# DLRM field-pair bilinear interactions followed by a three-layer top network

A Trainium2 kernel in raw Bass, and a series of changes to it. Each change is traced through the code, then its result is given.

Sixteen small-table fields are looked up by one-hot matmuls: VectorE and ScalarE build the one-hots, PE picks the upper bf16 halves and lower bytes into PSUM, and ScalarE rebuilds the fp32 values in `xt`. The other 24 fields are gathered from DRAM by GpSimd and transposed into `xt` by VectorE. For each of 49 units PE multiplies pair matrices into three rotating double-bank slots of `y_ps`, VectorE multiplies the result by the partner embeddings into `prod`, and PE sums those products into `z_ps`, which is copied block by block into `z_t`. Blocks 1 to 5 of layer 1 are accumulated through `t_ps`, ScalarE and GpSimd while the units run; blocks 0 and 6, then layers 2 and 3 follow at the end. All engines are ordered by counting semaphores such as `y_done`, `prod_done`, `sum_done` and `z_out`.

## The inputs

The reference program's inputs, by name, type and shape:

~~~text
dense_ctx: float32 [512, 16]
ids: int32 [512, 40]
tbl_0: float32 [12500, 32]
tbl_1: float32 [1000, 32]
tbl_2: float32 [12500, 32]
tbl_3: float32 [1000, 32]
tbl_4: float32 [12500, 32]
tbl_5: float32 [1000, 32]
tbl_6: float32 [1250, 32]
tbl_7: float32 [12500, 32]
tbl_8: float32 [1250, 32]
tbl_9: float32 [1000, 32]
tbl_10: float32 [1250, 32]
tbl_11: float32 [125000, 32]
tbl_12: float32 [12500, 32]
tbl_13: float32 [1250, 32]
tbl_14: float32 [125000, 32]
tbl_15: float32 [12500, 32]
tbl_16: float32 [12500, 32]
tbl_17: float32 [1000, 32]
tbl_18: float32 [1250, 32]
tbl_19: float32 [1000, 32]
tbl_20: float32 [12500, 32]
tbl_21: float32 [1000, 32]
tbl_22: float32 [12500, 32]
tbl_23: float32 [1000, 32]
tbl_24: float32 [1000, 32]
tbl_25: float32 [1250, 32]
tbl_26: float32 [12500, 32]
tbl_27: float32 [1250, 32]
tbl_28: float32 [1250, 32]
tbl_29: float32 [1000, 32]
tbl_30: float32 [125000, 32]
tbl_31: float32 [125000, 32]
tbl_32: float32 [12500, 32]
tbl_33: float32 [12500, 32]
tbl_34: float32 [1250, 32]
tbl_35: float32 [125000, 32]
tbl_36: float32 [125000, 32]
tbl_37: float32 [1250, 32]
tbl_38: float32 [1000, 32]
tbl_39: float32 [1250, 32]
W_top1: float32 [796, 512]
b_top1: float32 [512]
W_top2: float32 [512, 256]
b_top2: float32 [256]
W_top3: float32 [256, 1]
L0_rec_bilinear_matrices: float32 [780, 32, 32]
~~~

## The kernel

This version passes the check below.

~~~python
from contextlib import ExitStack
import numpy as np
import concourse.bass as bass
from concourse import mybir
F32 = mybir.dt.float32
I32 = mybir.dt.int32
I16 = mybir.dt.int16
U16 = mybir.dt.uint16
U8 = mybir.dt.uint8
BF16 = mybir.dt.bfloat16
ALU = mybir.AluOpType
ACT = mybir.ActivationFunctionType
P = 128
BATCH, FIELDS, DIM, DENSE = 512, 40, 32, 16
BT = BATCH // P
G = P // DIM
GROUPS = FIELDS // G
COUPLES = GROUPS // 2
SPLIT = (5, 0)
UNITS = GROUPS * GROUPS // 2 - 1
PER_BLOCK = DIM // G
BLOCKS = -(-UNITS // PER_BLOCK)
FIRST_UNITS = UNITS - (BLOCKS - 1) * PER_BLOCK
N1, N2 = 512, 256
M1, M2 = N1 // P, N2 // P
FIELD = [
    [1, 3, 5, 9], [17, 19, 21, 23], [0, 2, 4, 7], [6, 8, 10, 13], [12, 15, 16, 20],
    [18, 25, 27, 28], [22, 26, 32, 33], [11, 14, 30, 31], [35, 36, 24, 29], [38, 34, 37, 39],
]
HOT_POS = [0, 1, 3, 5]
HOT_ROWS = [8, 8, 10, 10]
HOTS = len(HOT_POS)
MAX_ROWS = max(HOT_ROWS)
ROUND = [(o, r) for o in range(HOTS) for r in range(HOT_ROWS[o])]
GATHER_POS = [t for t in range(GROUPS) if t not in HOT_POS]
GATHERS = len(GATHER_POS)
CHUNKS = BATCH // DIM
PICKED_FIRST = {2: (5, 4)}
UNIT = []
for c in range(COUPLES):
    UNIT += [(t, u) for t in PICKED_FIRST.get(c, (2 * c, 2 * c + 1)) for u in range(2 * c) if (t, u) != SPLIT]
    UNIT += [(2 * c, 2 * c), (2 * c + 1, 2 * c + 1)]
FREE_ROW = [1, 0, 1, 2, 3]
STARS = [
    [None, "a0 a2 a3 b0", "a0 a3 b0 b1", "a0 b0 b1 b2", "a0 b1 b2 b3", "a0 a1 b2 b3", "a0 a1 a2 b3", "a0 a1 a2 a3"],
    ["a1 a2 a3 b0", None, "a1 a3 b0 b1", "a1 b0 b1 b2", "a1 b1 b2 b3", "a0 a1 b2 b3", "a0 a1 a2 b3", "a0 a1 a2 a3"],
    ["a1 a2 a3 b0", "a2 a3 b0 b1", None, "a2 b0 b1 b2", "a2 b1 b2 b3", "a0 a2 b2 b3", "a0 a1 a2 b3", "a0 a1 a2 a3"],
    ["a3 b0 b1 b2", "a0 a3 b0 b1", "a0 a1 a3 b0", None, "a3 b1 b2 b3", "a2 a3 b2 b3", "a1 a2 a3 b3", "a0 a1 a2 a3"],
]
MIX_RING = 2
def leaves(g, s):
    star = STARS[FREE_ROW[g // 2]][G * (g % 2) + s]
    return star and [(g - g % 2 + "ab".index(v[0]), int(v[1])) for v in star.split()]
def mix_row(g, s):
    free = FREE_ROW[g // 2]
    return s - (s > free) if g % 2 == 0 else s
def mix_slot(g, s):
    return GROUPS + 3 * (g % (2 * MIX_RING)) + mix_row(g, s)
def partner(t, u, s):
    if t != u:
        return t
    if t % 2 == 0 and s == FREE_ROW[t // 2]:
        return SPLIT[0] if t > 0 else t
    if t % 2 == 1 and s == G - 1:
        return t ^ 1
    return mix_slot(t, s)
def moving(t, u, s):
    return SPLIT[1] if t == u and 0 < t and t % 2 == 0 and s == FREE_ROW[t // 2] else u
def place(t, u, s):
    return s ^ int(partner(t, u, s & ~1) > partner(t, u, s | 1))
def mix_pieces(g):
    pieces = []
    for s in range(G):
        if leaves(g, s) is None or (g % 2 == 1 and s == G - 1):
            continue
        for jj, (source, q) in enumerate(leaves(g, s)):
            if jj > 0 and pieces[-1][2] == source and pieces[-1][3] + pieces[-1][4] == q:
                pieces[-1][4] += 1
            else:
                pieces.append([mix_slot(g, s), jj, source, q, 1])
    return pieces
HEAD_AFTER = 2
REST_AFTER = 4
MATS_EARLY = 4
W1_EARLY = 5
Y_SLOTS = 3
PROD_UNITS = 4
LAG = 2
WARM = 14
HOT_RING = 6
UPPER_LEAD = 2
BY_SCALAR = {14: 0, 33: 1}
ONES_RING = 2
EARLY_UNIT = {31: 0, 34: 1, 36: 2}
LATE_SUMS = {2: [], **{k: [k - 3] for k in range(3, 10)}, 10: [7, 8]}
PIECE_RING = 2
HOT_BANK = [(0, 1), (2, 3), (4, 5), (6, 7)]
MAT_CHUNKS = [2, 2, 4, 4, 6, 6, 8, 8, 9]
MAT0 = [sum(MAT_CHUNKS[:c]) for c in range(len(MAT_CHUNKS) + 1)]
SEL_COLS = DIM - G
L1_HALF = BATCH // 2
L1_STEP = [(b, m) for b in range(1, BLOCKS - 1) for m in range(M1)]
LATE_SLOT = [(2 * UNITS - 3 + n) % Y_SLOTS for n in range(Y_SLOTS)]
LATE_BANK = [2 * LATE_SLOT[1], 2 * LATE_SLOT[1] + 1, 2 * LATE_SLOT[0], 2 * LATE_SLOT[0] + 1]
L2_BANK = [2 * LATE_SLOT[2], 2 * LATE_SLOT[2] + 1]
QUARTERS = 4
TURN_STEPS = [17, 23, 31, 39]
AFTER = {
    "l1": sorted([*(k for k in range(11, UNITS) if k - 1 not in TURN_STEPS), *TURN_STEPS, 45, 48]),
    "turn": [1, 10, 17, 23, 31, 39],
}
def place_of(k):
    if k < FIRST_UNITS:
        return 0, k
    b, r = divmod(k - FIRST_UNITS, PER_BLOCK)
    return b + 1, r
def last_unit(b):
    return FIRST_UNITS + b * PER_BLOCK - 1
def schedule():
    steps = []
    for k in range(UNITS + LAG):
        if k < UNITS:
            steps.append(("unit", k))
        for summed in LATE_SUMS.get(k, [k - LAG] if k >= LAG else []):
            steps.append(("sum", summed))
            b, r = place_of(summed)
            if summed == last_unit(b):
                steps.append(("z", b))
        steps += [("l1", n) for n, after in enumerate(AFTER["l1"]) if after == k]
    return steps
def picked(o):
    return sum(HOT_ROWS[:o + 1])
def first_round(o):
    return sum(HOT_ROWS[:o])
def bass_dlrm_tower(nc, ids, rows, hot_ids, numbers, negatives, hot_tables, dense, mats, w1, b1, w2, b2, w3, select, out):
    steps = schedule()
    def x_there(engine, t):
        if t in HOT_POS:
            engine.wait_ge(x_out, 2 * HOT_POS.index(t) + 2)
        else:
            engine.wait_ge(turned, GATHER_POS.index(t) + 1)
    vector_rounds = [j for j in range(len(ROUND)) if j not in BY_SCALAR]
    scalar_rounds = [j for j in range(len(ROUND)) if j in BY_SCALAR]
    with ExitStack() as ctx:
        def sb(name, shape, dt=F32):
            return ctx.enter_context(nc.sbuf_tensor(name, shape, dt))
        def ps(name, shape, dt=F32):
            return ctx.enter_context(nc.psum_tensor(name, shape, dt))
        def sem(name):
            return ctx.enter_context(nc.semaphore(name))
        ids_sb = sb("ids_sb", [P, 2, GATHERS * CHUNKS], I32)
        row = sb("row", [P, GATHERS * CHUNKS], I32)
        x_rows = sb("x_rows", [P, GATHERS, CHUNKS, DIM])
        xt = sb("xt", [P, GROUPS + 3 * 2 * MIX_RING, BATCH])
        m_sb = sb("m_sb", [P, UNITS, P])
        prod = sb("prod", [P, PROD_UNITS, G, BATCH])
        z_t = sb("z_t", [P, BLOCKS, BATCH])
        y = sb("y", [P, P])
        w2_sb = sb("w2_sb", [P, M1, N2])
        w3_sb = sb("w3_sb", [P, M2, DIM])
        b1_sb = sb("b1_sb", [P, M1])
        b2_sb = sb("b2_sb", [P, M2])
        sel = sb("sel", [P, SEL_COLS + DIM])
        hot_id = sb("hot_id", [P, HOTS, G * BATCH], I16)
        number = sb("number", [P, HOTS, MAX_ROWS])
        negative = sb("negative", [P, len(BY_SCALAR) + 1])
        hot = sb("hot", [P, HOT_RING, G, BATCH], BF16)
        table = sb("table", [P, HOTS, G, MAX_ROWS * DIM])
        plane = sb("plane", [P, PIECE_RING, 2, G, MAX_ROWS * DIM], BF16)
        layer_cols = hot_id[:].rearrange("p o c -> p (o c)").bitcast(F32)
        h1 = layer_cols[:, 0:M1 * BATCH].rearrange("p (m b) -> p m b", m=M1)
        h2 = layer_cols[:, M1 * BATCH:(M1 + M2) * BATCH].rearrange("p (c b) -> p c b", c=M2)
        weight_cols = table[:].rearrange("p o f c -> p (o f c)")
        w1_sb = weight_cols[:, 0:BLOCKS * N1].rearrange("p (b n) -> p b n", b=BLOCKS)
        hot_cols = hot[:].rearrange("p n f c -> p (n f c)").bitcast(F32)
        plane_cols = plane[:].rearrange("p n s f c -> p (n s f c)").bitcast(F32)
        row_cols = x_rows[:].rearrange("p g c d -> p (g c d)")
        part_sb = [None, None, hot_cols[:, 0:M1 * BATCH], hot_cols[:, M1 * BATCH:2 * M1 * BATCH], plane_cols[:, 0:M1 * BATCH],
                   row_cols[:, 0:M1 * BATCH]]
        part_free = [None, None, None, None, None, 4]
        def ones(j):
            if j in BY_SCALAR:
                n = 2 * (scalar_rounds.index(j) % ONES_RING)
                return z_t[:, 1 + n:3 + n, :].rearrange("p b c -> p (b c)").bitcast(BF16).rearrange(
                    "p (f c) -> p f c", f=G)
            return hot[:, vector_rounds.index(j) % HOT_RING, :, :]
        def upper(words):
            return words.bitcast(BF16).rearrange("p f (c two) -> p f c two", two=2)[:, :, :, 1]
        def low_byte(words, n):
            return words.bitcast(U8).rearrange("p f (c four) -> p f c four", four=4)[:, :, :, n]
        def halves(words, dt):
            return words.bitcast(dt).rearrange("p (b two) -> p b two", two=2)
        y_ps = ps("y_ps", [P, 2 * Y_SLOTS, BATCH])
        z_ps = ps("z_ps", [P, BATCH])
        t_ps = ps("t_ps", [P, BATCH])
        def hot_bank(o, which):
            n = HOT_BANK[o][which]
            return y_ps[:, n, :] if n < 2 * Y_SLOTS else (z_ps[:] if n == 2 * Y_SLOTS else t_ps[:])
        ids_in = sem("ids_in")
        cleared = sem("cleared")
        ones_half = sem("ones_half")
        ones_done = sem("ones_done")
        row_done = sem("row_done")
        number_in = sem("number_in")
        negative_in = sem("negative_in")
        hot_id_in = [sem(f"hot_id_in{o}") for o in range(HOTS)]
        table_in = [sem(f"table_in{o}") for o in range(HOTS)]
        sel_in = sem("sel_in")
        w1_in = sem("w1_in")
        w1_rest_in = sem("w1_rest_in")
        head_in = sem("head_in")
        w2_in = sem("w2_in")
        gathered = [sem(f"gathered{g}") for g in range(GATHERS)]
        mats_in = [sem(f"mats_in{c}") for c in range(len(MAT_CHUNKS))]
        plane_done = [sem(f"plane_done{o}") for o in range(HOTS)]
        hot_done = sem("hot_done")
        hot_used = sem("hot_used")
        turned = sem("turned")
        mixed = [sem(f"mixed{g}") for g in range(GROUPS)]
        part_done = sem("part_done")
        joined = sem("joined")
        x_out = sem("x_out")
        t_out = sem("t_out")
        y_done = sem("y_done")
        prod_done = sem("prod_done")
        sum_done = sem("sum_done")
        z_out = sem("z_out")
        spread = sem("spread")
        z_last = sem("z_last")
        l1_done = sem("l1_done")
        l1_added = sem("l1_added")
        l1_out = sem("l1_out")
        l2_done = sem("l2_done")
        l2_out = sem("l2_out")
        l3_done = sem("l3_done")
        y_out = sem("y_out")
        stored = sem("stored")
        block = ctx.enter_context(nc.Block())
        @block.gpsimd
        def _(pool):
            pool.wait_ge(ids_in, 16)
            nc.gpsimd.tensor_tensor(row[:], ids_sb[:, 0, :], ids_sb[:, 1, :], ALU.add).then_inc(row_done, 1)
            pool.wait_ge(row_done, 1)
            for g in range(GATHERS):
                for c in range(CHUNKS):
                    n = g * CHUNKS + c
                    pool.indirect_dma_start(out=x_rows[:, g, c, :], out_offset=None, in_=rows,
                                            in_offset=bass.IndirectOffsetOnAxis(ap=row[:, n:n + 1], axis=0)
                                            ).then_inc(gathered[g], 16)
            for n, (b, m) in enumerate(L1_STEP):
                if b > 1:
                    pool.wait_ge(t_out, n + 1)
                    if b > 2:
                        pool.wait_ge(joined, L1_STEP.index((b - 1, m)) - M1 + 1)
                    nc.gpsimd.tensor_tensor(h1[:, m, :], part_sb[b][:, m * BATCH:(m + 1) * BATCH], h1[:, m, :],
                                            ALU.add).then_inc(joined, 1)
        @block.sync
        def _(sp):
            def load_mats(c):
                sp.dma_start(m_sb[:, MAT0[c]:MAT0[c + 1], :], mats[:, MAT0[c]:MAT0[c + 1], :]).then_inc(mats_in[c], 16)
            def load_hot_ids(o):
                sp.dma_start(hot_id[:, o, :], hot_ids[:, o, :]).then_inc(hot_id_in[o], 16)
            def load_tables(o):
                cols = slice(0, HOT_ROWS[o] * DIM)
                sp.dma_start(table[:, o, :, cols], hot_tables[:, o, :, cols]).then_inc(table_in[o], 16)
            sp.dma_start(ids_sb[:], ids).then_inc(ids_in, 16)
            load_hot_ids(0)
            load_tables(0)
            load_hot_ids(1)
            load_tables(1)
            load_hot_ids(2)
            load_tables(2)
            load_hot_ids(3)
            load_tables(3)
            for c in range(MATS_EARLY):
                load_mats(c)
            sp.dma_start(b1_sb[:], b1).then_inc(head_in, 16)
            sp.dma_start(b2_sb[:], b2).then_inc(head_in, 16)
            sp.dma_start(w3_sb[:], w3).then_inc(head_in, 16)
            for g in range(GROUPS):
                if g == HEAD_AFTER:
                    sp.dma_start(w1_sb[:, 0:W1_EARLY, :], w1[:, 0:W1_EARLY, :]).then_inc(w1_in, 16)
                if g == REST_AFTER:
                    for c in range(MATS_EARLY, len(MAT_CHUNKS)):
                        load_mats(c)
                    sp.wait_ge(hot_used, len(ROUND))
                    sp.dma_start(w1_sb[:, W1_EARLY:, :], w1[:, W1_EARLY:, :]).then_inc(w1_rest_in, 16)
                    sp.dma_start(w2_sb[:], w2).then_inc(w2_in, 16)
                if g >= 2 * MIX_RING:
                    sp.wait_ge(prod_done, 2 * UNIT.index((g - 2 * MIX_RING, g - 2 * MIX_RING)) + 2)
                x_there(sp, g)
                x_there(sp, g ^ 1)
                for slot, jj, source, q, n in mix_pieces(g):
                    sp.dma_start(xt[jj * DIM:(jj + n) * DIM, slot, :],
                                 xt[q * DIM:(q + n) * DIM, source, :]).then_inc(mixed[g], 16)
            sp.wait_ge(y_out, 1)
            sp.dma_start(out.rearrange("(q b) o -> q (b o)", q=QUARTERS), y[0:P:DIM, :]).then_inc(stored, 16)
            sp.wait_ge(stored, 16)
        @block.scalar
        def _(act):
            act.dma_start(number[:], numbers).then_inc(number_in, 16)
            act.dma_start(negative[:], negatives).then_inc(negative_in, 16)
            act.dma_start(sel[:], select).then_inc(sel_in, 16)
            def make_planes(o):
                pieces = 2 if o == 0 else 1
                n = HOT_ROWS[o] * DIM // pieces
                act.wait_ge(table_in[o], 16)
                if o >= PIECE_RING:
                    act.wait_ge(hot_used, picked(o - PIECE_RING))
                for piece in range(pieces):
                    cols = slice(piece * n, (piece + 1) * n)
                    for byte in (1, 0):
                        nc.scalar.activation(plane[:, o % PIECE_RING, byte, :, cols], low_byte(table[:, o, :, :], byte)[:, :, cols],
                                             ACT.Copy, scale=256.0 if byte else 1.0).then_inc(plane_done[o], 1)
            def make_ones(j):
                o, r = ROUND[j]
                n = scalar_rounds.index(j)
                act.wait_ge(hot_id_in[o], 16)
                act.wait_ge(negative_in, 16)
                columns = ones(j).rearrange("p f b -> p (f b)")
                nc.scalar.activation(columns, hot_id[:, o, :], ACT.Abs, bias=negative[:, n:n + 1]).then_inc(ones_half, 1)
                act.wait_ge(ones_half, n + 1)
                nc.scalar.activation(columns, columns, ACT.Relu, bias=negative[:, len(BY_SCALAR):],
                                     scale=-1.0).then_inc(ones_done, 1)
            def rebuild(o):
                words = xt[:, HOT_POS[o], :]
                act.wait_ge(hot_used, picked(o) - UPPER_LEAD)
                nc.scalar.activation(halves(words, BF16)[:, :, 1], hot_bank(o, 0), ACT.Copy).then_inc(x_out, 1)
                act.wait_ge(hot_used, picked(o))
                nc.scalar.activation(halves(words, U16)[:, :, 0], hot_bank(o, 1), ACT.Copy).then_inc(x_out, 1)
            make_planes(0)
            make_planes(1)
            make_ones(scalar_rounds[0])
            rebuild(0)
            make_planes(2)
            rebuild(1)
            make_planes(3)
            make_ones(scalar_rounds[1])
            rebuild(2)
            rebuild(3)
            for what, k in steps:
                if what == "l1" and k % 2 == 1:
                    b, m = L1_STEP[k // 2]
                    act.wait_ge(part_done, k // 2 + 1)
                    if b == 1:
                        if m == 0:
                            act.wait_ge(head_in, 16 * 3)
                        nc.scalar.activation(h1[:, m, :], t_ps[:], ACT.Identity, bias=b1_sb[:, m:m + 1]).then_inc(t_out, 1)
                    else:
                        if m == 0 and part_free[b]:
                            act.wait_ge(turned, part_free[b])
                        nc.scalar.activation(part_sb[b][:, m * BATCH:(m + 1) * BATCH], t_ps[:], ACT.Copy).then_inc(t_out, 1)
                if what == "z" and k < BLOCKS - 1:
                    act.wait_ge(sum_done, last_unit(k) + 1)
                    nc.scalar.activation(z_t[:, k, :], z_ps[:], ACT.Copy).then_inc(z_out, 1)
                    if k == 0:
                        act.wait_ge(z_out, 1)
                        for q in range(G):
                            for s in range(G):
                                if s != q:
                                    act.dma_start(z_t[q * DIM + s * G:q * DIM + (s + 1) * G, 0, :],
                                                  z_t[s * DIM + s * G:s * DIM + (s + 1) * G, 0, :]).then_inc(spread, 16)
                            act.dma_start(z_t[q * DIM + DENSE:(q + 1) * DIM, 0, :], dense).then_inc(spread, 16)
            for m in range(M1):
                act.wait_ge(l1_added, m + 1)
                nc.scalar.activation(h1[:, m, :], h1[:, m, :], ACT.Relu).then_inc(l1_out, 1)
            for c in range(M2):
                act.wait_ge(l2_done, c + 1)
                nc.scalar.activation(h2[:, c, :], y_ps[:, L2_BANK[c], :], ACT.Relu,
                                     bias=b2_sb[:, c:c + 1]).then_inc(l2_out, 1)
            act.wait_ge(l3_done, 1)
            nc.scalar.activation(y[:], t_ps[:, 0:P], ACT.Copy).then_inc(y_out, 1)
        @block.vector
        def _(dve):
            nc.vector.memset(prod[:, 0, 0, :], 0.0).then_inc(cleared, 1)
            dve.wait_ge(number_in, 16)
            for k in range(len(ROUND)):
                o, r = ROUND[k]
                if r == 0:
                    dve.wait_ge(hot_id_in[o], 16)
                if k not in BY_SCALAR:
                    n = vector_rounds.index(k)
                    if n >= HOT_RING:
                        dve.wait_ge(hot_used, vector_rounds[n - HOT_RING] + 1)
                    nc.vector.tensor_scalar(ones(k).rearrange("p f b -> p (f b)"), hot_id[:, o, :],
                                            number[:, o, r:r + 1], None, ALU.is_equal).then_inc(hot_done, 1)
            for k in range(UNITS):
                for g in [g for g, before in enumerate(AFTER["turn"]) if before == k]:
                    t = GATHER_POS[g]
                    dve.wait_ge(gathered[g], 16 * CHUNKS)
                    nc.vector.transpose(xt[:, t, :], x_rows[:, g, :, :].rearrange("p c d -> p (c d)")).then_inc(turned, 1)
                t, u = UNIT[k]
                if u != t and all(v == w or v != t for v, w in UNIT[:k]):
                    x_there(dve, t)
                if u == t:
                    dve.wait_ge(mixed[t], 16 * len(mix_pieces(t)))
                    x_there(dve, t ^ 1)
                    if t % 2 == 0 and t > 0:
                        x_there(dve, SPLIT[0])
                    pairs = [sorted(partner(t, u, s) for s in (2 * half, 2 * half + 1)) for half in range(2)]
                    partners = [xt[:, low:high + 1:high - low, :] for low, high in pairs]
                else:
                    partners = [xt[:, t, :].unsqueeze(1).to_broadcast([P, 2, BATCH])] * 2
                for half in range(2):
                    slot = (2 * k + half) % Y_SLOTS
                    dve.wait_ge(y_done, 2 * k + half + 1)
                    if half == 0 and k >= PROD_UNITS:
                        dve.wait_ge(sum_done, k - PROD_UNITS + 1)
                    nc.vector.tensor_tensor(prod[:, k % PROD_UNITS, 2 * half:2 * half + 2, :],
                                            y_ps[:, 2 * slot:2 * slot + 2, :], partners[half],
                                            ALU.mult).then_inc(prod_done, 1)
            dve.wait_ge(sum_done, UNITS)
            nc.vector.tensor_copy(z_t[:, BLOCKS - 1, :], z_ps[:]).then_inc(z_last, 1)
            for m in range(M1):
                dve.wait_ge(joined, L1_STEP.index((BLOCKS - 2, m)) - M1 + 1)
                dve.wait_ge(l1_done, m + 1)
                nc.vector.tensor_tensor(h1[:, m, :], y_ps[:, LATE_BANK[m], :], h1[:, m, :], ALU.add).then_inc(l1_added, 1)
        @block.tensor
        def _(pe):
            chunks_seen = 0
            def by_columns(bank, weights, columns, start, stop):
                for q in range(G):
                    last = nc.tensor.matmul(bank[q * DIM:(q + 1) * DIM, :], weights[:, q * DIM:(q + 1) * DIM], columns,
                                            start=start, stop=stop, skip_group_check=True)
                return last
            def first_block():
                pe.wait_ge(spread, 16 * G * G)
                for m in range(M1):
                    rows = slice(m * DIM, (m + 1) * DIM)
                    nc.tensor.matmul(y_ps[:, LATE_BANK[m], :], w1_sb[rows, 0, m * P:(m + 1) * P], z_t[rows, 0, :],
                                     start=True, stop=False, skip_group_check=True)
            def first_steps(k):
                nonlocal chunks_seen
                t, u = UNIT[k]
                if MAT0[chunks_seen] <= k:
                    pe.wait_ge(mats_in[chunks_seen], 16)
                    chunks_seen += 1
                if all(w != u for _, w in UNIT[:k]):
                    x_there(pe, u)
                for s in range(G):
                    half = 2 * k + s // 2
                    slot = half % Y_SLOTS
                    if s % 2 == 0 and half >= Y_SLOTS:
                        pe.wait_ge(prod_done, half - Y_SLOTS + 1)
                    elif s % 2 == 0:
                        pe.wait_ge(x_out, 2 * half + 2)
                    rows = slice(s * DIM, (s + 1) * DIM)
                    last = nc.tensor.matmul(y_ps[:, 2 * slot + place(t, u, s) % 2, :], m_sb[rows, k, :], xt[rows, moving(t, u, s), :],
                                            start=True, stop=True)
                    if s % 2 == 1:
                        last.then_inc(y_done, 1)
            pe.wait_ge(cleared, 1)
            zeros = prod[:, 0, 0, :].bitcast(BF16)
            for _ in range(WARM):
                nc.tensor.matmul(y_ps[:, 0, :], zeros[:, BATCH:BATCH + P], zeros[:, 0:BATCH], start=True, stop=True)
            def pick(j, piece, bank, first, last):
                o, r = ROUND[j]
                for f in range(G):
                    done = nc.tensor.matmul(bank[f * DIM:(f + 1) * DIM, :], piece[:, f, r * DIM:(r + 1) * DIM], ones(j)[:, f, :],
                                            start=first, stop=last, skip_group_check=True)
                return done
            for j in range(len(ROUND) + UPPER_LEAD):
                if j in EARLY_UNIT:
                    first_steps(EARLY_UNIT[j])
                if j < len(ROUND):
                    o, r = ROUND[j]
                    if j in BY_SCALAR:
                        pe.wait_ge(ones_done, scalar_rounds.index(j) + 1)
                    else:
                        pe.wait_ge(hot_done, vector_rounds.index(j) + 1)
                    if r == 0:
                        pe.wait_ge(table_in[o], 16)
                    pick(j, upper(table[:, o, :, :]), hot_bank(o, 0), r == 0, r == HOT_ROWS[o] - 1)
                if j >= UPPER_LEAD:
                    o, r = ROUND[j - UPPER_LEAD]
                    if r == 0:
                        pe.wait_ge(plane_done[o], 2)
                    if o == 0 and r == HOT_ROWS[0] // 2:
                        pe.wait_ge(plane_done[o], 4)
                    pick(j - UPPER_LEAD, plane[:, o % PIECE_RING, 1, :, :], hot_bank(o, 1), r == 0, False)
                    pick(j - UPPER_LEAD, plane[:, o % PIECE_RING, 0, :, :], hot_bank(o, 1), False,
                         r == HOT_ROWS[o] - 1).then_inc(hot_used, 1)
            for what, k in steps:
                if what == "l1":
                    n, half = divmod(k, 2)
                    b, m = L1_STEP[n]
                    if half == 0:
                        if n == 0:
                            pe.wait_ge(w1_in, 16)
                            pe.wait_ge(x_out, 2 * HOTS)
                        else:
                            pe.wait_ge(t_out, n)
                        if (b, m) == (W1_EARLY, 0):
                            pe.wait_ge(w1_rest_in, 16)
                        pe.wait_ge(z_out, b + 1)
                    part = slice(half * L1_HALF, (half + 1) * L1_HALF)
                    last = by_columns(t_ps[:, part], w1_sb[:, b, m * P:(m + 1) * P], z_t[:, b, part], True, True)
                    if half == 1:
                        last.then_inc(part_done, 1)
                if what == "unit":
                    if k not in EARLY_UNIT.values():
                        first_steps(k)
                if what == "sum":
                    b, r = place_of(k)
                    first = r == 0
                    if k == 0:
                        pe.wait_ge(sel_in, 16)
                        pe.wait_ge(x_out, 2 * HOTS)
                    if r == 0 and b >= 1:
                        pe.wait_ge(z_out, b)
                    pe.wait_ge(prod_done, 2 * k + 2)
                    for s in range(G):
                        spot = s if b == 0 else r
                        window = sel[:, SEL_COLS - G * spot:SEL_COLS - G * spot + DIM]
                        last = nc.tensor.matmul(z_ps[s * DIM:(s + 1) * DIM, :], window, prod[:, k % PROD_UNITS, place(*UNIT[k], s), :],
                                                start=first, stop=(k == last_unit(b)), skip_group_check=True)
                    last.then_inc(sum_done, 1)
            first_block()
            pe.wait_ge(z_last, 1)
            for m in range(M1):
                by_columns(y_ps[:, LATE_BANK[m], :], w1_sb[:, BLOCKS - 1, m * P:(m + 1) * P],
                           z_t[:, BLOCKS - 1, :], False, True).then_inc(l1_done, 1)
            pe.wait_ge(w2_in, 16)
            for m in range(M1):
                pe.wait_ge(l1_out, m + 1)
                for c in range(M2):
                    last = by_columns(y_ps[:, L2_BANK[c], :], w2_sb[:, m, c * P:(c + 1) * P], h1[:, m, :],
                                      m == 0, m == M1 - 1)
                    if m == M1 - 1:
                        last.then_inc(l2_done, 1)
            pe.wait_ge(t_out, len(L1_STEP))
            for c in range(M2):
                pe.wait_ge(l2_out, c + 1)
                for q in range(QUARTERS):
                    last = nc.tensor.matmul(t_ps[q * DIM:(q + 1) * DIM, 0:P], w3_sb[:, c, :], h2[:, c, q * P:(q + 1) * P],
                                            start=(c == 0), stop=(c == M2 - 1), skip_group_check=True)
            last.then_inc(l3_done, 1)
def pair_index(i, j):
    return i * FIELDS - i * (i + 1) // 2 + j - i - 1
def kernel(**inputs):
    import concourse.bacc as bacc
    from concourse.bass_utils import run_bass_kernel_spmd
    a = {k: np.asarray(v) for k, v in inputs.items()}
    pairs = a["L0_rec_bilinear_matrices"]
    w_top1 = a["W_top1"]
    mats = np.zeros((G, DIM, UNITS, G, DIM), pairs.dtype)
    w1 = np.zeros((BLOCKS, P, N1), w_top1.dtype)
    for k, (t, u) in enumerate(UNIT):
        b, r = place_of(k)
        for s in range(G):
            v, row = moving(t, u, s), partner(t, u, s)
            if t != u or v != u:
                ends = [(row, jj) for jj in range(G)]
            else:
                ends = leaves(t, s) or []
            for jj, (w, q) in enumerate(ends):
                i, j = FIELD[v][s], FIELD[w][q]
                mats[s, :, k, jj, :] = pairs[pair_index(i, j)] if i < j else pairs[pair_index(j, i)].T
                if b == 0:
                    w1[0, G * s + jj::DIM] = w_top1[pair_index(min(i, j), max(i, j))]
                else:
                    w1[b, DIM * s + G * r + jj] = w_top1[pair_index(min(i, j), max(i, j))]
    for q in range(DENSE):
        w1[0, DENSE + q::DIM] = w_top1[FIELDS * (FIELDS - 1) // 2 + q]
    w3 = np.zeros((P, M2, DIM), a["W_top3"].dtype)
    w3[:, :, 0] = a["W_top3"].reshape(M2, P).T
    select = np.zeros((P, SEL_COLS + DIM), np.float32)
    for p in range(P):
        select[p, SEL_COLS + p // DIM] = 1.0
    ids = np.ascontiguousarray(a["ids"])
    lower = ids.view(np.int16).reshape(BATCH, FIELDS, 2)[:, :, 0]
    gather_fields = [f for t in GATHER_POS for f in FIELD[t]]
    by_chunk = ids[:, gather_fields].reshape(CHUNKS, DIM, GATHERS, G)
    sizes = [len(a[f"tbl_{f}"]) for f in gather_fields]
    starts = np.array([sum(sizes[:n]) for n in range(len(sizes))], np.int32).reshape(GATHERS, G)
    first_rows = np.broadcast_to(starts.T[:, None, :, None], (G, DIM, GATHERS, CHUNKS))
    hot_fields = [f for p in HOT_POS for f in FIELD[p]]
    numbers = np.zeros((P, HOTS, MAX_ROWS), np.float32)
    for o in range(HOTS):
        n = HOT_ROWS[o]
        numbers[:, o, :n] = np.arange(P * n).reshape(P, n)
    negatives = np.ones((P, len(BY_SCALAR) + 1), np.float32)
    for n, j in enumerate(sorted(BY_SCALAR)):
        o, r = ROUND[j]
        negatives[:, n] = -(np.arange(P) * HOT_ROWS[o] + r)
    hot_tables = np.zeros((P, HOTS, G, MAX_ROWS, DIM), np.float32)
    for o, t in enumerate(HOT_POS):
        for f in range(G):
            rows = a[f"tbl_{FIELD[t][f]}"]
            padded = np.zeros((P * HOT_ROWS[o], DIM), rows.dtype)
            padded[:len(rows)] = rows
            hot_tables[:, o, f, :HOT_ROWS[o]] = padded.reshape(P, HOT_ROWS[o], DIM)
    arrays = {
        "ids": np.stack([by_chunk.transpose(3, 1, 2, 0), first_rows]).reshape(2, P, GATHERS * CHUNKS).transpose(1, 0, 2),
        "rows": np.concatenate([a[f"tbl_{f}"] for f in gather_fields]),
        "hot_ids": np.broadcast_to(lower[:, hot_fields].T.reshape(1, HOTS, G * BATCH), (P, HOTS, G * BATCH)),
        "numbers": numbers,
        "negatives": negatives,
        "hot_tables": hot_tables.reshape(P, HOTS, G, MAX_ROWS * DIM),
        "dense": a["dense_ctx"].T,
        "mats": mats.reshape(P, UNITS, P),
        "w1": w1.transpose(1, 0, 2),
        "b1": a["b_top1"].reshape(M1, P).T,
        "w2": a["W_top2"].reshape(M1, P, N2).transpose(1, 0, 2),
        "b2": a["b_top2"].reshape(M2, P).T,
        "w3": w3,
        "select": select,
    }
    arrays = {k: np.ascontiguousarray(v) for k, v in arrays.items()}
    nc = bacc.Bacc("TRN2", target_bir_lowering=False, num_devices=1)
    dram = {k: nc.dram_tensor(k, v.shape, mybir.dt.from_np(v.dtype), kind="ExternalInput").ap() for k, v in arrays.items()}
    out = nc.dram_tensor("out", (BATCH, 1), F32, kind="ExternalOutput").ap()
    bass_dlrm_tower(nc, out=out, **dram)
    r = run_bass_kernel_spmd(nc, [arrays], core_ids=[0])
    return r.results[0]["out"]
~~~

## The check

Each version is built for the chip and then run in the instruction-level simulator with its race detector on. The run must end, and the outputs must be finite and agree with the reference within bounds. A version can fail by a data race (a PSUM bank conflict among them), a semaphore race, a deadlock, NaN or inf, wrong values, a read of memory that it has not written, or a refusal by the build. The simulator fills memory that was never written with NaN and refuses most reads of bytes that still belong to an earlier tile.

## Change 1, to the kernel above

~~~diff
--- before.py
+++ after.py
@@ -104,6 +104,7 @@
 LATE_BANK = [2 * LATE_SLOT[1], 2 * LATE_SLOT[1] + 1, 2 * LATE_SLOT[0], 2 * LATE_SLOT[0] + 1]
 L2_BANK = [2 * LATE_SLOT[2], 2 * LATE_SLOT[2] + 1]
 QUARTERS = 4
+L2_PIECE = [(0, slice(0, BATCH)), (1, slice(0, BATCH // 2)), (1, slice(BATCH // 2, BATCH))]
 TURN_STEPS = [17, 23, 31, 39]
 AFTER = {
     "l1": sorted([*(k for k in range(11, UNITS) if k - 1 not in TURN_STEPS), *TURN_STEPS, 45, 48]),
@@ -193,6 +194,8 @@
         y_ps = ps("y_ps", [P, 2 * Y_SLOTS, BATCH])
         z_ps = ps("z_ps", [P, BATCH])
         t_ps = ps("t_ps", [P, BATCH])
+        def l2_bank(n):
+            return z_ps[:] if n == len(L2_PIECE) - 1 else y_ps[:, L2_BANK[n], :]
         def hot_bank(o, which):
             n = HOT_BANK[o][which]
             return y_ps[:, n, :] if n < 2 * Y_SLOTS else (z_ps[:] if n == 2 * Y_SLOTS else t_ps[:])
@@ -201,6 +204,7 @@
         ones_half = sem("ones_half")
         ones_done = sem("ones_done")
         row_done = sem("row_done")
+        rows_done = sem("rows_done")
         number_in = sem("number_in")
         negative_in = sem("negative_in")
         hot_id_in = [sem(f"hot_id_in{o}") for o in range(HOTS)]
@@ -232,6 +236,7 @@
         l1_out = sem("l1_out")
         l2_done = sem("l2_done")
         l2_out = sem("l2_out")
+        l2_rest_out = sem("l2_rest_out")
         l3_done = sem("l3_done")
         y_out = sem("y_out")
         stored = sem("stored")
@@ -239,9 +244,11 @@
         @block.gpsimd
         def _(pool):
             pool.wait_ge(ids_in, 16)
-            nc.gpsimd.tensor_tensor(row[:], ids_sb[:, 0, :], ids_sb[:, 1, :], ALU.add).then_inc(row_done, 1)
+            nc.gpsimd.tensor_tensor(row[:, 0:CHUNKS], ids_sb[:, 0, 0:CHUNKS], ids_sb[:, 1, 0:CHUNKS], ALU.add).then_inc(row_done, 1)
             pool.wait_ge(row_done, 1)
             for g in range(GATHERS):
+                if g == 1:
+                    pool.wait_ge(rows_done, 1)
                 for c in range(CHUNKS):
                     n = g * CHUNKS + c
                     pool.indirect_dma_start(out=x_rows[:, g, c, :], out_offset=None, in_=rows,
@@ -366,13 +373,16 @@
                 nc.scalar.activation(h1[:, m, :], h1[:, m, :], ACT.Relu).then_inc(l1_out, 1)
             for c in range(M2):
                 act.wait_ge(l2_done, c + 1)
-                nc.scalar.activation(h2[:, c, :], y_ps[:, L2_BANK[c], :], ACT.Relu,
+                part = slice(0, BATCH if c < M2 - 1 else BATCH // 2)
+                nc.scalar.activation(h2[:, c, part], y_ps[:, L2_BANK[c], part], ACT.Relu,
                                      bias=b2_sb[:, c:c + 1]).then_inc(l2_out, 1)
             act.wait_ge(l3_done, 1)
             nc.scalar.activation(y[:], t_ps[:, 0:P], ACT.Copy).then_inc(y_out, 1)
         @block.vector
         def _(dve):
             nc.vector.memset(prod[:, 0, 0, :], 0.0).then_inc(cleared, 1)
+            dve.wait_ge(ids_in, 16)
+            nc.vector.tensor_tensor(row[:, CHUNKS:], ids_sb[:, 0, CHUNKS:], ids_sb[:, 1, CHUNKS:], ALU.add).then_inc(rows_done, 1)
             dve.wait_ge(number_in, 16)
             for k in range(len(ROUND)):
                 o, r = ROUND[k]
@@ -415,6 +425,12 @@
                 dve.wait_ge(joined, L1_STEP.index((BLOCKS - 2, m)) - M1 + 1)
                 dve.wait_ge(l1_done, m + 1)
                 nc.vector.tensor_tensor(h1[:, m, :], y_ps[:, LATE_BANK[m], :], h1[:, m, :], ALU.add).then_inc(l1_added, 1)
+            n = len(L2_PIECE) - 1
+            c, part = L2_PIECE[n]
+            dve.wait_ge(head_in, 16 * 3)
+            dve.wait_ge(l2_done, n + 1)
+            nc.vector.tensor_scalar(h2[:, c, part], l2_bank(n)[:, part], b2_sb[:, c:c + 1], 0.0,
+                                    ALU.add, ALU.max).then_inc(l2_rest_out, 1)
         @block.tensor
         def _(pe):
             chunks_seen = 0
@@ -523,8 +539,8 @@
             pe.wait_ge(w2_in, 16)
             for m in range(M1):
                 pe.wait_ge(l1_out, m + 1)
-                for c in range(M2):
-                    last = by_columns(y_ps[:, L2_BANK[c], :], w2_sb[:, m, c * P:(c + 1) * P], h1[:, m, :],
+                for n, (c, part) in enumerate(L2_PIECE):
+                    last = by_columns(l2_bank(n)[:, part], w2_sb[:, m, c * P:(c + 1) * P], h1[:, m, part],
                                       m == 0, m == M1 - 1)
                     if m == M1 - 1:
                         last.then_inc(l2_done, 1)
@@ -532,6 +548,8 @@
             for c in range(M2):
                 pe.wait_ge(l2_out, c + 1)
                 for q in range(QUARTERS):
+                    if c == M2 - 1 and q == QUARTERS // 2:
+                        pe.wait_ge(l2_rest_out, 1)
                     last = nc.tensor.matmul(t_ps[q * DIM:(q + 1) * DIM, 0:P], w3_sb[:, c, :], h2[:, c, q * P:(q + 1) * P],
                                             start=(c == 0), stop=(c == M2 - 1), skip_group_check=True)
             last.then_inc(l3_done, 1)
~~~

The row-index add is split between GpSimd and VectorE, and layer 2's second column chunk is computed as two half-batch pieces, the last in `z_ps` and finished by VectorE. Two things are to be checked: whether VectorE's add gives exact int32 indices in `row[:, CHUNKS:]` before any gather reads them, and whether `z_ps` has been read out by `z_last` before the layer-2 matmuls overwrite it.

`row` has 96 columns, 16 for each of six gather groups. GpSimd adds columns 0–15 behind `ids_in`; VectorE waits for the same full 16, adds columns 16–95 and raises `rows_done`. Group `g` reads columns 16g to 16g + 15, and `pool.wait_ge(rows_done, 1)` stands before the first gather of `g` = 1. The Trainium skill's VectorE page has integers computed in fp32, exact below 2^24. Each sum is a row number in `rows`, at 128 bytes a row, so a sum could reach 2^24 only with 2 GiB of rows or more.

The copy `nc.vector.tensor_copy(z_t[:, BLOCKS - 1, :], z_ps[:])` follows all 49 sums and raises `z_last` on completion. PE passes `pe.wait_ge(z_last, 1)` before its layer-1 matmuls of block 6, which precede layer 2. ScalarE's six block copies out of `z_ps` end before block 6 starts, through `pe.wait_ge(z_out, b)`. `z_ps` is free. Afterwards ScalarE takes `l2_done` 1 and 2 for banks 2 and 3, VectorE takes 3 for `z_ps`, and PE reads `h2[:, 1, 256:]` behind `l2_rest_out`.

Verdict: it passes the check.

Result: the version passed the check.

## Change 2, on top of change 1

~~~diff
--- before.py
+++ after.py
@@ -300,9 +300,6 @@
                 for slot, jj, source, q, n in mix_pieces(g):
                     sp.dma_start(xt[jj * DIM:(jj + n) * DIM, slot, :],
                                  xt[q * DIM:(q + n) * DIM, source, :]).then_inc(mixed[g], 16)
-            sp.wait_ge(y_out, 1)
-            sp.dma_start(out.rearrange("(q b) o -> q (b o)", q=QUARTERS), y[0:P:DIM, :]).then_inc(stored, 16)
-            sp.wait_ge(stored, 16)
         @block.scalar
         def _(act):
             act.dma_start(number[:], numbers).then_inc(number_in, 16)
@@ -371,13 +368,14 @@
             for m in range(M1):
                 act.wait_ge(l1_added, m + 1)
                 nc.scalar.activation(h1[:, m, :], h1[:, m, :], ACT.Relu).then_inc(l1_out, 1)
-            for c in range(M2):
-                act.wait_ge(l2_done, c + 1)
-                part = slice(0, BATCH if c < M2 - 1 else BATCH // 2)
-                nc.scalar.activation(h2[:, c, part], y_ps[:, L2_BANK[c], part], ACT.Relu,
-                                     bias=b2_sb[:, c:c + 1]).then_inc(l2_out, 1)
+            for n, (c, part) in enumerate(L2_PIECE[:-1]):
+                act.wait_ge(l2_done, n + 1)
+                nc.scalar.activation(h2[:, c, part], l2_bank(n)[:, part], ACT.Relu, bias=b2_sb[:, c:c + 1]).then_inc(l2_out, 1)
             act.wait_ge(l3_done, 1)
             nc.scalar.activation(y[:], t_ps[:, 0:P], ACT.Copy).then_inc(y_out, 1)
+            act.wait_ge(y_out, 1)
+            act.dma_start(out.rearrange("(q b) o -> q (b o)", q=QUARTERS), y[0:P:DIM, :]).then_inc(stored, 16)
+            act.wait_ge(stored, 16)
         @block.vector
         def _(dve):
             nc.vector.memset(prod[:, 0, 0, :], 0.0).then_inc(cleared, 1)
~~~

The final store of `y` moves from the sync queue to the ScalarE queue, and ScalarE's layer-2 loop now iterates over `L2_PIECE[:-1]`. Two things are to be checked: whether the store reads `y` only after the last activation has completed and finishes before the kernel ends, and whether the rewritten loop keeps the same banks, columns and `l2_done` and `l2_out` counts.

`nc.scalar.activation(y[:], t_ps[:, 0:P], ACT.Copy)` carries `.then_inc(y_out, 1)`, an increment attached to the engine instruction, which fires when it completes. `act.wait_ge(y_out, 1)` stands between it and the `dma_start` on the same queue, so the store reads finished values. The store is the one DMA that counts on `stored`, and `act.wait_ge(stored, 16)` asks for the full 16, at which its data has landed in `out`. The sync queue now ends with its mix copies, which VectorE awaits through `mixed[t]` in units (t, t).

`L2_PIECE[:-1]` holds (0, columns 0–511) and (1, columns 0–255). For n = 0 and 1, `l2_bank(n)` is `y_ps[:, L2_BANK[n], :]`, banks 2 and 3; only n = 2 selects `z_ps`. These are the banks and columns of the version it starts from. The waits are `l2_done` 1 and 2 of PE's three increments, VectorE keeps the third, and `l2_out` reaches the 2 that PE's `pe.wait_ge(l2_out, c + 1)` needs.

Verdict: it passes the check.

Result: the version passed the check.

## Change 3, to the kernel above

~~~diff
--- before.py
+++ after.py
@@ -232,6 +232,7 @@
         l1_out = sem("l1_out")
         l2_done = sem("l2_done")
         l2_out = sem("l2_out")
+        l2_rest_out = sem("l2_rest_out")
         l3_done = sem("l3_done")
         y_out = sem("y_out")
         stored = sem("stored")
@@ -366,7 +367,8 @@
                 nc.scalar.activation(h1[:, m, :], h1[:, m, :], ACT.Relu).then_inc(l1_out, 1)
             for c in range(M2):
                 act.wait_ge(l2_done, c + 1)
-                nc.scalar.activation(h2[:, c, :], y_ps[:, L2_BANK[c], :], ACT.Relu,
+                part = slice(0, BATCH if c < M2 - 1 else BATCH // 2)
+                nc.scalar.activation(h2[:, c, part], y_ps[:, L2_BANK[c], part], ACT.Relu,
                                      bias=b2_sb[:, c:c + 1]).then_inc(l2_out, 1)
             act.wait_ge(l3_done, 1)
             nc.scalar.activation(y[:], t_ps[:, 0:P], ACT.Copy).then_inc(y_out, 1)
@@ -415,6 +417,10 @@
                 dve.wait_ge(joined, L1_STEP.index((BLOCKS - 2, m)) - M1 + 1)
                 dve.wait_ge(l1_done, m + 1)
                 nc.vector.tensor_tensor(h1[:, m, :], y_ps[:, LATE_BANK[m], :], h1[:, m, :], ALU.add).then_inc(l1_added, 1)
+            c, part = M2 - 1, slice(BATCH // 2, BATCH)
+            dve.wait_ge(l2_done, M2)
+            nc.vector.tensor_scalar(h2[:, c, part], y_ps[:, L2_BANK[c], part], b2_sb[:, c:c + 1], 0.0,
+                                    ALU.add, ALU.max).then_inc(l2_rest_out, 1)
         @block.tensor
         def _(pe):
             chunks_seen = 0
@@ -532,6 +538,8 @@
             for c in range(M2):
                 pe.wait_ge(l2_out, c + 1)
                 for q in range(QUARTERS):
+                    if c == M2 - 1 and q == QUARTERS // 2:
+                        pe.wait_ge(l2_rest_out, 1)
                     last = nc.tensor.matmul(t_ps[q * DIM:(q + 1) * DIM, 0:P], w3_sb[:, c, :], h2[:, c, q * P:(q + 1) * P],
                                             start=(c == 0), stop=(c == M2 - 1), skip_group_check=True)
             last.then_inc(l3_done, 1)
~~~

The ReLU of layer 2's last column chunk is divided by batch half, with ScalarE taking the first half and VectorE the second. Two things are to be checked: whether the ScalarE and VectorE reads of the bank `L2_BANK[M2 - 1]` of `y_ps` are kept apart in time, and whether VectorE's read of `b2_sb` is ordered after the load counted by `head_in`.

`L2_BANK` is [2, 3], and `y_ps[:, 3, :]` holds 512 fp32 values per partition, exactly one 2 KiB bank. For c = 1 ScalarE reads columns 0–255 of it behind `act.wait_ge(l2_done, c + 1)`, a wait for 2. VectorE reads columns 256–511 on the same 128 partitions behind `dve.wait_ge(l2_done, M2)`, also 2. One PE increment opens both waits. The last count ScalarE took from VectorE is `l1_added` at 4, raised before VectorE's new read; `l2_rest_out` is awaited by PE alone, and `l2_out` likewise. The two reads of bank 3 are unordered.

`b2_sb` is loaded under `head_in`. ScalarE waited for its full 48 before the first layer-1 activation, PE waits for ScalarE's later `l1_out`, and VectorE waits for PE's `l2_done`. That read is ordered through the chain.

The Trainium skill's PSUM page counts two engines reading one bank and quadrant together as a collision, even on disjoint columns, with wrong data returned. Bank 3 is therefore raced by ScalarE and VectorE.

Verdict: it fails with a data race.

Result: the version failed with a data race.

~~~text
PsumBankConflict: PSUM bank conflict (core 0): Activation READ(y_ps) and the earlier DVE READ(y_ps) both use PSUM bank 3, partitions 0-31, and nothing orders them: the earlier instruction is DVE instruction #145 and engine Activation is only synchronized with DVE instructions through #144. Two engines may not access one 2048-byte PSUM bank within the same 32-partition quadrant at the same time, reads included and whether or not their bytes overlap (here partitions 0-127 on DVE and 0-127 on Activation): the bank is one single-ported RAM per partition and the hardware does not arbitrate. On trn2 the NEFF runs to completion and NRT reports TRAINIUM_NC_ERROR_TYPE_PSUM_COLLISION (NRT_EXEC_COMPLETED_WITH_ERR, code 1004), a colliding read can return corrupted data and a colliding Activation or DVE write is mostly dropped; measured for every pairing of a PE write, an Activation read or write and a DVE read or write in one block, clean across quadrants and across banks. Order the two with a semaphore wait, or put them on different banks. (neuron-cc's scheduler fences such pairs, in a pass concourse does not run; Tile serializes the accesses to each PSUM bank.)
[cut]
~~~

## Change 4, to the kernel above

~~~diff
--- before.py
+++ after.py
@@ -31,6 +31,9 @@
 HOT_ROWS = [8, 8, 10, 10]
 HOTS = len(HOT_POS)
 MAX_ROWS = max(HOT_ROWS)
+HALF_IDS = G * BATCH // 2
+HALF_ROWS = HOT_ROWS[0] // 2
+SPLIT_ROUNDS = 3
 ROUND = [(o, r) for o in range(HOTS) for r in range(HOT_ROWS[o])]
 GATHER_POS = [t for t in range(GROUPS) if t not in HOT_POS]
 GATHERS = len(GATHER_POS)
@@ -86,13 +89,13 @@
 Y_SLOTS = 3
 PROD_UNITS = 4
 LAG = 2
-WARM = 14
+WARM = 12
 HOT_RING = 6
 UPPER_LEAD = 2
 BY_SCALAR = {14: 0, 33: 1}
 ONES_RING = 2
 EARLY_UNIT = {31: 0, 34: 1, 36: 2}
-LATE_SUMS = {2: [], **{k: [k - 3] for k in range(3, 10)}, 10: [7, 8]}
+LATE_SUMS = {2: [], 3: [0], 4: [1, 2]}
 PIECE_RING = 2
 HOT_BANK = [(0, 1), (2, 3), (4, 5), (6, 7)]
 MAT_CHUNKS = [2, 2, 4, 4, 6, 6, 8, 8, 9]
@@ -104,9 +107,8 @@
 LATE_BANK = [2 * LATE_SLOT[1], 2 * LATE_SLOT[1] + 1, 2 * LATE_SLOT[0], 2 * LATE_SLOT[0] + 1]
 L2_BANK = [2 * LATE_SLOT[2], 2 * LATE_SLOT[2] + 1]
 QUARTERS = 4
-TURN_STEPS = [17, 23, 31, 39]
 AFTER = {
-    "l1": sorted([*(k for k in range(11, UNITS) if k - 1 not in TURN_STEPS), *TURN_STEPS, 45, 48]),
+    "l1": sorted([*range(11, UNITS), 45, 48]),
     "turn": [1, 10, 17, 23, 31, 39],
 }
 def place_of(k):
@@ -203,8 +205,10 @@
         row_done = sem("row_done")
         number_in = sem("number_in")
         negative_in = sem("negative_in")
-        hot_id_in = [sem(f"hot_id_in{o}") for o in range(HOTS)]
-        table_in = [sem(f"table_in{o}") for o in range(HOTS)]
+        first_ids_in = [sem(f"first_ids_in{half}") for half in range(2)]
+        first_table_in = [sem(f"first_table_in{half}") for half in range(2)]
+        hot_id_in = [None] + [sem(f"hot_id_in{o}") for o in range(1, HOTS)]
+        table_in = [None] + [sem(f"table_in{o}") for o in range(1, HOTS)]
         sel_in = sem("sel_in")
         w1_in = sem("w1_in")
         w1_rest_in = sem("w1_rest_in")
@@ -263,9 +267,15 @@
             def load_tables(o):
                 cols = slice(0, HOT_ROWS[o] * DIM)
                 sp.dma_start(table[:, o, :, cols], hot_tables[:, o, :, cols]).then_inc(table_in[o], 16)
+            def load_first_group():
+                for half in range(2):
+                    cols = slice(half * HALF_IDS, (half + 1) * HALF_IDS)
+                    sp.dma_start(hot_id[:, 0, cols], hot_ids[:, 0, cols]).then_inc(first_ids_in[half], 16)
+                for half in range(2):
+                    cols = slice(half * HALF_ROWS * DIM, (half + 1) * HALF_ROWS * DIM)
+                    sp.dma_start(table[:, 0, :, cols], hot_tables[:, 0, :, cols]).then_inc(first_table_in[half], 16)
             sp.dma_start(ids_sb[:], ids).then_inc(ids_in, 16)
-            load_hot_ids(0)
-            load_tables(0)
+            load_first_group()
             load_hot_ids(1)
             load_tables(1)
             load_hot_ids(2)
@@ -304,10 +314,10 @@
             def make_planes(o):
                 pieces = 2 if o == 0 else 1
                 n = HOT_ROWS[o] * DIM // pieces
-                act.wait_ge(table_in[o], 16)
                 if o >= PIECE_RING:
                     act.wait_ge(hot_used, picked(o - PIECE_RING))
                 for piece in range(pieces):
+                    act.wait_ge(first_table_in[piece] if o == 0 else table_in[o], 16)
                     cols = slice(piece * n, (piece + 1) * n)
                     for byte in (1, 0):
                         nc.scalar.activation(plane[:, o % PIECE_RING, byte, :, cols], low_byte(table[:, o, :, :], byte)[:, :, cols],
@@ -374,7 +384,15 @@
         def _(dve):
             nc.vector.memset(prod[:, 0, 0, :], 0.0).then_inc(cleared, 1)
             dve.wait_ge(number_in, 16)
-            for k in range(len(ROUND)):
+            for half in range(2):
+                dve.wait_ge(first_ids_in[half], 16)
+                cols = slice(half * HALF_IDS, (half + 1) * HALF_IDS)
+                for k in range(SPLIT_ROUNDS):
+                    made = nc.vector.tensor_scalar(ones(k).rearrange("p f b -> p (f b)")[:, cols], hot_id[:, 0, cols],
+                                                   number[:, 0, k:k + 1], None, ALU.is_equal)
+                    if half == 1:
+                        made.then_inc(hot_done, 1)
+            for k in range(SPLIT_ROUNDS, len(ROUND)):
                 o, r = ROUND[k]
                 if r == 0:
                     dve.wait_ge(hot_id_in[o], 16)
@@ -468,7 +486,9 @@
                         pe.wait_ge(ones_done, scalar_rounds.index(j) + 1)
                     else:
                         pe.wait_ge(hot_done, vector_rounds.index(j) + 1)
-                    if r == 0:
+                    if o == 0 and r % HALF_ROWS == 0:
+                        pe.wait_ge(first_table_in[r // HALF_ROWS], 16)
+                    if o > 0 and r == 0:
                         pe.wait_ge(table_in[o], 16)
                     pick(j, upper(table[:, o, :, :]), hot_bank(o, 0), r == 0, r == HOT_ROWS[o] - 1)
                 if j >= UPPER_LEAD:
~~~

The first hot group's ids and table load in halves, its first three one-hot rounds are built by halves, and the warm-up, late sums and `l1` steps are retimed. Two things are to be checked: whether each `hot_done` count implies both halves of that round's `ones(k)` are written, and whether every read of `table[:, 0]` follows the `first_table_in` semaphore covering its columns.

`HALF_IDS` is 1024. VectorE first builds columns 0–1023 of rounds 0, 1 and 2 without an increment, then columns 1024–2047 of the same rounds, each raising `hot_done`. Each half waits for its own `first_ids_in[half]` at 16. VectorE's queue is strict FIFO, so the increment on a round's second half also covers its first half. PE waits for 1, 2 and 3 on rounds 0 to 2, so each count covers both halves. Rounds 3 to 7 need no further id wait.

`HALF_ROWS * DIM` is 128. `make_planes(0)` uses pieces of 8 × 32 // 2 = 128 columns and waits for `first_table_in[piece]` before each. PE's round r reads columns 32r to 32r + 31 and waits for half 0 at r = 0 and half 1 at r = 4. Every read is covered by its own load's semaphore.

The retimed sums still run 0 to 48 in order, and layer-1 block b, for b from 1 to 5, starts at step 8b + 3, one step after its `z_out` source.

Verdict: it passes the check.

Result: the version passed the check.
